# A change to a kernel

A Trainium2 kernel in raw Bass. Each change is traced through the code before it is run; then its result is given, and at the end why.

## The inputs

From the reference program:

~~~python
kernel_name = 'mk_hybrid_d1_jaxref_r8_a42d21'
~~~

The reference program's inputs, by name, type and shape:

~~~text
L0_attn_a_u: float32 [16, 256, 128]
L0_attn_a_W_in: float32 [548, 128]
L0_attn_a_conv_w: float32 [288, 1, 4]
L0_attn_a_conv_b: float32 [288]
L0_attn_a_dt_bias: float32 [4]
L0_attn_a_A_log: float32 [4]
L0_attn_a_D: float32 [4]
L0_attn_a_norm_w: float32 [256]
L0_attn_a_W_out: float32 [128, 256]
L0_attn_b_Win: float32 [512, 128]
L0_attn_b_A_log: float32 [256, 16]
L0_attn_b_WB: float32 [16, 128]
L0_attn_b_WC: float32 [16, 128]
L0_attn_b_Wdt: float32 [256, 128]
L0_attn_b_bdt: float32 [256]
L0_attn_b_dt_bias: float32 [256]
L0_attn_b_gamma: float32 [256]
L0_attn_b_beta: float32 [256]
L0_attn_b_Wout: float32 [128, 256]
L0_ffn_wqkv: float32 [2, 128, 1536]
L0_ffn_q_scale: float32 [2, 64]
L0_ffn_k_scale: float32 [2, 64]
L0_ffn_wo: float32 [2, 512, 128]
L0_ffn_ln_g: float32 [2, 128]
L0_ffn_ln_b: float32 [2, 128]
L0_ffn_w1: float32 [2, 128, 682]
L0_ffn_b1: float32 [2, 682]
L0_ffn_w2: float32 [2, 341, 128]
L0_ffn_b2: float32 [2, 128]
~~~

## The kernel

This version passes the check below. Parts that the changes do not touch are left out, as marked.

~~~python
import numpy as np
import concourse.bass as bass
from concourse import mybir
from contextlib import ExitStack
D, SEQ, BATCH = 128, 256, 16
NT = 2 * SEQ
PAIRS = BATCH // 2
NTOK = BATCH * SEQ
HEADS, DH, WINDOW, DEPTH = 8, 64, 64, 2
INNER = HEADS * DH
HID = 341
HID_TILES = [(0, 128), (128, 128), (256, HID - 256)]
DI = 256
NS = 16
SSD_HEADS = 4
CONV = 4
# ... lines 17 to 20 left out
LN_UNSCALE = 16 * float(np.log(2.0))
NORM_CLIP = 1e12
EPS = 1e-5
def layout(sizes):
    at, out = 0, {}
    for name, n in sizes:
        out[name] = (at, n)
        at += n
# ... lines 29 to 35 stand in the diff
REST, N_REST = layout(
    [("rotary", 2 * 4 * DH)]
    + [(f"{name}{l}", n) for l in range(DEPTH) for name, n in LAYER]
    + [("b_win", 4 * 128), ("b_wbc", 32), ("b_wdt", 2 * 128), ("b_alog", 2 * NS), ("b_bdt", 2), ("b_dtb", 2),
       ("b_gamma", 2), ("b_beta", 2), ("b_wout", 2 * 128)])
BF, N_BF = layout([("ident16", 128), ("band", 384), ("causal", 384), ("sel", 32 * 128)])
def program(nc, x_in, first_in, rest_in, bf_in, out):
# ... lines 43 to 45 left out
    with ctx:
        def sb(name, shape, dt=f32):
            return ctx.enter_context(nc.sbuf_tensor(name, shape, dt))
        def sem(name):
            return ctx.enter_context(nc.semaphore(name))
        X = sb("X", [128, NTOK])
# ... lines 52 to 54 left out
        def F(name, a=0, b=None, p=128):
            at, n = FIRST[name]
            return first[0:p, at + a:at + (n if b is None else b)]
        def W(name, a=0, b=None, p0=0, p=128):
            at, n = REST[name]
            return rest[p0:p, at + a:at + (n if b is None else b)]
        def T16(name, a=0, b=None, p=128):
            at, n = BF[name]
            return tabs16[0:p, at + a:at + (n if b is None else b)]
# ... lines 64 to 66 left out
        def shared(phase, shape):
            at = used.get(phase, 0)
            n = int(np.prod(shape[1:]))
            used[phase] = at + n
            assert used[phase] <= ARENA
            a = arena[0:shape[0], at:at + n]
            if len(shape) == 3:
                a = a.rearrange("p (a b) -> p a b", a=shape[1])
            if len(shape) == 4:
                a = a.rearrange("p (a b c) -> p a b c", a=shape[1], b=shape[2])
            return a
        psum = ctx.enter_context(nc.psum_tensor("psum", [128, 8, 512], f32))
        bank = [psum[:, k, :] for k in range(8)]
        STAT = bank[7]
        XC = sb("XC", [128, NT])
        CEN = sb("CEN", [128, NT])
        LSQ = sb("LSQ", [128, NT])
        LLOG = LRS = LSQ
        LRS2 = sb("LRS2", [128, NT])
        CEN2 = sb("CEN2", [128, NT])
        LSQ2 = sb("LSQ2", [128, NT])
        ln_in = sem("ln_in")
        ln_mean = sem("ln_mean")
        ln_cen = sem("ln_cen")
        ln_sq = sem("ln_sq")
        ln_var = sem("ln_var")
# ... lines 93 to 122 stand in the diff
        dt_bias_b = sb("dt_bias_b", [128, 2])
        out_bias_b = sb("out_bias_b", [128, 1])
        tab = sb("tab", [128, DEPTH, 2, 4, DH])
        b1f = sb("b1f", [128, DEPTH, 6])
        in_first = sem("in_first")
        in_x = sem("in_x")
        in_rest = sem("in_rest")
        pre_a = sem("pre_a")
        pre_aexp = sem("pre_aexp")
        pre_ps = sem("pre_ps")
        pre_fold = sem("pre_fold")
        pre_b = sem("pre_b")
        XN = sb("XN", [128, 2, SEQ + CONV - 1])
        ZS = shared("ssd", [128, 2, NT])
# ... lines 137 to 151 stand in the diff
        a_sp = sem("a_sp")
        a_spd = sem("a_spd")
        a_adt1 = sem("a_adt1")
        a_adt = sem("a_adt")
        a_xtp = sem("a_xtp")
        a_xt = sem("a_xt")
        a_cb = sem("a_cb")
        a_am = sem("a_am")
        a_seg = sem("a_seg")
        a_lm = sem("a_lm")
        a_mm = sem("a_mm")
        a_y = sem("a_y")
        a_yd = sem("a_yd")
        a_yg = sem("a_yg")
        a_ysq = sem("a_ysq")
        a_ms = sem("a_ms")
        a_log = sem("a_log")
        a_rs = sem("a_rs")
        a_yn = sem("a_yn")
        a_out = sem("a_out")
        a_x = sem("a_x")
# ... lines 173 to 176 left out
        OT = shared("layers", [128, 4, NT])
# ... lines 178 to 191 left out
        GE = shared("layers", [128, 3, NT])
        S_BANK, P_BANK, O_BANK = (0, 1), 2, 4
        QK_BANK = (5, 6)
# ... lines 195 to 296 left out
        LN_A, LN_M = 0, PAIRS
        class Slot:
            def __init__(self, eng, ph, i, j, last=None):
                self.eng, self.ph, self.i, self.j = eng, ph, i, j
                last = j if last is None else last
# ... lines 302 to 308 left out
            def side(self, m=0):
# ... lines 310 to 313 left out
            def tokens(self, m):
                at = (self.j + m) % PAIRS * NT
                return bass.ds(self.i * (2 * NT) + at, NT) if self.looped else slice(at, at + NT)
            def wait(self, semaphore, per, n, slot=0):
                self.count(semaphore, 2 * per, per * (SLOTS * self.ph + self.j + slot) + n)
# ... lines 319 to 343 left out
        class Turn:
# ... lines 345 to 350 left out
            def wait(self, semaphore, per, n, pair=0):
                const = per * (self.j + pair) + n
                if self.looped:
                    assert const > 0
                    self.eng.wait_ge(semaphore, self.i * (2 * per) + const)
                elif const > 0:
                    self.eng.wait_ge(semaphore, const)
            def tokens(self, m):
                at = (self.j + m) * NT
                return bass.ds(self.i * (2 * NT) + at, NT) if self.looped else slice(at, at + NT)
        def pairs(eng, turn):
            turn(Turn(eng, 0, -1))
            turn(Turn(eng, 0, 0))
            with eng.Fori(0, PAIRS // 2 - 1) as i:
                for j in (1, 2):
                    turn(Turn(eng, i, j))
            turn(Turn(eng, 0, PAIRS - 1))
            turn(Turn(eng, 0, PAIRS))
# ... lines 369 to 375 left out
        def _(sp_):
            sp_.dma_start(first[:, :], first_in).then_inc(in_first, 16)
            sp_.dma_start(X[:, :], x_in).then_inc(in_x, 16)
            sp_.dma_start(tabs16[:, :], bf_in).then_inc(in_first, 16)
            sp_.dma_start(rest[:, :], rest_in).then_inc(in_rest, 16)
            with sp_.Fori(0, PAIRS) as i:
                sp_.wait_ge(f_x, i + (PAIRS + 1))
                sp_.dma_start(out[:, bass.ds(i * NT, NT)], X[:, bass.ds(i * NT, NT)]).then_inc(out_done, 16)
            sp_.wait_ge(out_done, 16 * PAIRS)
# ... lines 385 to 401 stand in the diff
                for n in range(8):
                    part = n % 2
                    k.wait(f_prod, 8, n + 1, slot=1)
                    nc.gpsimd.tensor_tensor(CQ[:, part, :], CQ[:, part, :], SQN[:, part, :], ALU.add).then_inc(f_rope, 1)
                    k.wait(f_rope, 8, n + 1, slot=1)
                    k.wait(f_sc, 8, n + 1, slot=1)
                    heads = CQ[:, part, :].rearrange("p (h d) -> p h d", d=DH)
                    nc.gpsimd.tensor_tensor(heads, heads, SC[:, part, :].unsqueeze(2).to_broadcast([128, HEADS, DH]),
                                            ALU.mult).then_inc(f_qk, 1)
            def layers_pool(ph):
                passes(pool, ph, pool_slot)
            pool.wait_ge(a_x, PAIRS)
            layers_pool(0)
            def pool_turn(t):
                for k in range(STEPS):
                    if t.states:
# ... lines 418 to 421 left out
                        nc.gpsimd.tensor_tensor(WU[:, k % DEEP, :], RG[:, k % DEEP, :], U[t.j % 2][:, k % 2, :],
                                                ALU.mult).then_inc(m_wu, 1)
                    if not t.after:
                        continue
                    if k == 20:
                        t.wait(m_ln, 1, 1, pair=1)
                        t.wait(m_lost, 1, 1, pair=1)
                        nc.gpsimd.tensor_tensor(LV[:, :, :], LV[:, :, :], AV[:, :, :], ALU.subtract).then_inc(m_l1p, 1)
                    if k == 22:
                        t.wait(m_l1p, 1, 1, pair=1)
                        t.wait(m_max, 2, 2, pair=1)
                        nc.gpsimd.tensor_tensor(LV[:, :, :], LV[:, :, :], PV[:, :, :], ALU.add).then_inc(m_dt, 1)
                    if k == 26:
# ... lines 435 to 437 left out
                        nc.gpsimd.tensor_tensor(U[(t.j + 1) % 2][:, :, :], LV[:, :, :], XI[:, :, :], ALU.mult).then_inc(m_u, 1)
            pairs(pool, pool_turn)
            pool.wait_ge(m_x, PAIRS)
            layers_pool(1)
        @block.tensor
        def _(pe):
# ... lines 444 to 513 stand in the diff
                for g in range(2):
                    for m, (at, size) in enumerate(HID_TILES):
                        mm(bank[0][0:size, 8 * l + 3 * g + m:8 * l + 3 * g + m + 1],
                           W(f"w1{l}", HID * g + at, HID * g + at + size), W(f"lb{l}"), start=True, stop=True)
            for k in range(2):
                last = mm(bank[0][:, 16:17], W("b_wout", 128 * k, 128 * k + 128), W("b_beta", k, k + 1),
                          start=k == 0, stop=k == 1)
            last.then_inc(pre_ps, 1)
            pe.wait_ge(pre_b, 1)
            def scores(k, m, u):
# ... lines 524 to 526 left out
                s, rows = bank[S_BANK[u % 2]], slice(64 * (h % 2), 64 * (h % 2) + 64)
# ... lines 528 to 533 left out
            def flip(k, m, u):
                k.wait(f_p, 16, u + 1, slot=m)
                k.wait(f_pta if u % 2 else f_ptd, 8, (u + 1) // 2, slot=m)
                for c in range(3):
                    last = nc.tensor.transpose(bank[P_BANK][:, 128 * c:128 * c + 128],
                                               P[:, u % 2, 128 * c:128 * c + 128], F("ident"))
                last.then_inc(f_ptp, 1)
# ... lines 541 to 552 left out
            def out_projection(k, half):
# ... lines 554 to 558 left out
                for j in (2 * half, 2 * half + 1):
                    last = mm(STAT, W(f"wo{l}", 128 * j, 128 * j + 128), OT[:, j, :], start=j == 0, stop=j == 3)
# ... lines 561 to 568 left out
            def hidden(k, half, m, done):
                at, size = HID_TILES[m]
# ... lines 571 to 589 left out
            def down_projection(k, m):
                size = HID_TILES[m][1]
                k.wait(f_ga, 3, max(m, 1) + 1, slot=-1)
                last = mm(STAT, W(f"w2{k.layer(-1)}", 128 * m, 128 * m + 128, p=size), GE[0:size, m, :],
# ... lines 594 to 677 left out
            def half_sum(k, weight, source, done):
                last = mm(STAT, weight(k), source[:, k, :], start=k == 0, stop=k == 1)
# ... lines 680 to 728 left out
            def pe_turn(t):
# ... lines 730 to 734 left out
                for k in range(STEPS):
# ... lines 736 to 744 left out
                    if t.states:
# ... lines 746 to 748 left out
                        mm(ACC_BANK[k % 2], F("ident"), PC[:, k % DEEP, :], start=k < 2, stop=k >= STEPS - 2).then_inc(m_acc, 1)
            pairs(pe, pe_turn)
            layers_pe(1)
        @block.scalar
        def _(act):
            A = nc.scalar.activation
            EXP_LN = "natural_log_exp_and_others"
            nc.scalar.preload_act_table_set(EXP_LN)
# ... lines 757 to 793 stand in the diff
                k.wait(f_ptp, 16, u - 1, slot=m)
                s = bank[S_BANK[u % 2]]
                A(P[:, u % 2, 64:256], s[:, 0:192], ACT.Exp, bias=NB[:, u % 2, 0:1], accum_out=LS[:, u % 2, 0:1])
                A(P[:, u % 2, 256:384], s[:, 256:384], ACT.Exp, bias=NB[:, u % 2, 1:2],
                  accum_out=LS[:, u % 2, 1:2]).then_inc(f_exp, 1)
            def flipped_act(k, m, u):
                k.wait(f_ptp, 16, u + 1, slot=m)
                k.wait(f_pv, 16, u - 1, slot=m)
                A(PT[:, 0, :], bank[P_BANK][:, 0:384], ACT.Copy).then_inc(f_pta, 1)
            def output(k, m, u):
# ... lines 804 to 807 left out
                A(OT[:, j, SEQ * b:SEQ * b + SEQ], bank[O_BANK][:, 0:256], ACT.Copy).then_inc(f_oe, 1)
            def square_centred(norm, wait, centred, square):
                wait(norm.cen)
                A(square, centred, ACT.Square).then_inc(norm.sq, 1)
            def inverse_root(norm, wait, variance, root):
                wait(norm.var)
                A(root, variance, ACT.Ln, bias=eps_col[:, :]).then_inc(norm.log, 1)
                wait(norm.log)
                A(root, root, ACT.Exp, scale=-0.5).then_inc(norm.rs, 1)
            def gelus(k):
                for m, (at, size) in enumerate(HID_TILES):
                    k.wait(f_g, 3, m + 1, slot=-1)
                    A(GE[0:size, m, :], HID_BANK[1][m][0:size, :], ACT.Gelu,
                      bias=b1f[0:size, k.layer(-1), 3 + m:4 + m]).then_inc(f_ge, 1)
                nc.scalar.preload_act_table_set(EXP_LN)
            def squares(k, m, n):
                k.wait(f_pj, 8, n + 1, slot=m)
                k.wait(f_rope, 8, n - 1, slot=m)
                A(SQN[:, n % 2, :], bank[QK_BANK[n % 2]], ACT.Square).then_inc(f_sq, 1)
            def values(k, tt):
                k.wait(f_vp, 4, tt + 1, slot=1)
                A(VT[k.side(1)][:, tt, :], V_BANK, ACT.Copy).then_inc(f_v, 1)
            def norms(k, m, n):
                k.wait(f_ss, 8, n + 1, slot=m)
                A(SL[:, n % 2, :], SS[:, n % 2, :], ACT.Ln, bias=floor_col[:, :], scale=SS_SCALE).then_inc(f_sl, 1)
                k.wait(f_sl, 8, n + 1, slot=m)
                A(SR[:, n % 2, :], SL[:, n % 2, :], ACT.Exp, bias=unscale_col[:, :], scale=-0.5).then_inc(f_sr, 1)
            def features(k, m, n):
                tt, part = divmod(n, 2)
# ... lines 837 to 887 left out
            def act_beginning(t, k):
# ... lines 889 to 916 left out
                elif k in (28, 30):
                    part = (k - 26) // 2
# ... lines 919 to 930 left out
            def act_turn(t):
                for k in range(STEPS):
                    if t.states:
# ... lines 934 to 938 left out
                        A(RG[:, k % DEEP, :], d, ACT.Sigmoid, bias=sg_bias[:, c:c + 1], scale=-1.0).then_inc(m_rg, 1)
                        t.wait(m_hs, 2 * STEPS, 2 * (k + 1 - DEEP))
                        A(AB[:, k % DEEP, :], d, ACT.Tanh, bias=th_bias[:, c:c + 1], scale=-0.5).then_inc(m_ab, 1)
# ... lines 942 to 953 left out
        def _(dve):
            v = nc.vector
            TT, TS, STT = v.tensor_tensor, v.tensor_scalar, v.scalar_tensor_tensor
            v.memset(eps_col[:, :], EPS)
            v.memset(floor_col[:, :], SS_FLOOR)
            v.memset(unscale_col[:, :], LN_UNSCALE)
            v.memset(XN[:, :, 0:CONV - 1], 0.0)
            v.memset(HA[:, :], 0.0)
            v.memset(HF[:, :], 0.0)
            v.memset(P[:, :, :], 0.0)
# ... lines 964 to 1027 stand in the diff
                for g in range(2):
                    for m, (at, size) in enumerate(HID_TILES):
                        c = 3 * g + m
                        TT(b1f[0:size, l, c:c + 1], bank[0][0:size, 8 * l + c:8 * l + c + 1],
                           W(f"b1{l}", c, c + 1, p=size), ALU.add)
                TS(W(f"w1{l}"), W(f"w1{l}"), W(f"lg{l}"), None, ALU.mult)
                for t in range(2):
                    TT(tab[:, l, t, :, :].rearrange("p a d -> p (a d)"), W("rotary", 4 * DH * t, 4 * DH * t + 4 * DH),
                       W(f"qks{l}"), ALU.mult)
# ... lines 1037 to 1042 left out
            TS(th_bias[:, :], W("b_alog"), -0.5, float(0.5 * np.log(2.0)), ALU.mult, ALU.add).then_inc(pre_b, 1)
            dve.wait_ge(pre_b, 1)
            dve.wait_ge(a_x, PAIRS)
            def shifted(src, dst, done):
                TS(dst[0:64, :], src[0:64, :], 1.0, None, ALU.mult)
                TS(dst[64:128, :].rearrange("p (b t) -> p b t", b=2)[:, :, 1:],
                   src[64:128, :].rearrange("p (b t) -> p b t", b=2)[:, :, 0:SEQ - 1], 1.0, None, ALU.mult).then_inc(done, 1)
# ... lines 1050 to 1054 left out
            def probabilities(k, m, u):
                k.wait(f_exp, 16, u + 1, slot=m)
                v.reciprocal(RC[:, u % 2, :], LS[:, u % 2, :]).then_inc(f_rc, 1)
                k.wait(f_rc, 16, u + 1, slot=m)
                TS(P[:, u % 2, 64:256], P[:, u % 2, 64:256], RC[:, u % 2, 0:1], None, ALU.mult)
                TS(P[:, u % 2, 256:384], P[:, u % 2, 256:384], RC[:, u % 2, 1:2], None, ALU.mult).then_inc(f_p, 1)
            def flipped_dve(k, m, u):
                k.wait(f_ptp, 16, u + 1, slot=m)
                k.wait(f_pv, 16, u - 1, slot=m)
                v.tensor_copy(PT[:, 1, :], bank[P_BANK][:, 0:384]).then_inc(f_ptd, 1)
# ... lines 1065 to 1082 left out
            def after_feed_forward(k):
# ... lines 1084 to 1086 left out
                if k.layer(-1) == DEPTH - 1:
                    k.wait(f_r2, 1, 1, slot=-1)
                    xs = X[:, k.tokens(-1)]
# ... lines 1090 to 1098 left out
            def products(k, m, n):
                tt, part = divmod(n, 2)
# ... lines 1101 to 1266 left out
def shape_tables():
    p = np.arange(128)
    one = np.ones((128, 128), np.float32)
    le = (p[:, None] <= p[None, :]).astype(np.float32)
    strict = (p[:, None] > p[None, :]).astype(np.float32)
    half = np.arange(0, DH, 2, dtype=np.float32)
# ... lines 1273 to 1276 left out
    scale = base[None, :] ** ((t.astype(np.float64) - SEQ // 2) / (WINDOW // 2))[:, None]
# ... lines 1278 to 1291 left out
    causal = np.concatenate([le > 0, np.ones((128, 128), bool), le > 0], 1)
    sel = np.zeros((128, 32, 128), np.float32)
    for s in range(32):
        for part in range(3):
# ... lines 1296 to 1301 left out
    for name, (at, n) in sizes.items():
# ... lines 1303 to 1305 left out
def kernel(**inputs):
# ... lines 1307 to 1309 left out
    g = {k: np.asarray(a) for k, a in inputs.items()}
    x = np.ascontiguousarray(g["L0_attn_a_u"].transpose(2, 0, 1).reshape(D, NTOK))
    f, r, b = shape_tables()
    A = {k[10:]: a for k, a in g.items() if k.startswith("L0_attn_a_")}
    B = {k[10:]: a for k, a in g.items() if k.startswith("L0_attn_b_")}
    L = {k[7:]: a for k, a in g.items() if k.startswith("L0_ffn_")}
    def cols(a, n):
# ... lines 1317 to 1323 stand in the diff
    for l in range(DEPTH):
        b1 = np.zeros((2, 3 * 128), np.float32)
        b1[:, :HID] = L["b1"][l].reshape(2, HID)
        w2 = np.zeros((3 * 128, D), np.float32)
        w2[:HID] = L["w2"][l]
        qs, ks = L["q_scale"][l], L["k_scale"][l]
        r.update({
            f"wqkv{l}": L["wqkv"][l], f"wo{l}": cols(L["wo"][l], 4),
            f"w1{l}": L["w1"][l], f"w2{l}": cols(w2, 3), f"b1{l}": b1.reshape(6, 128).T, f"b2{l}": L["b2"][l][:, None],
            f"lg{l}": L["ln_g"][l][:, None], f"lb{l}": L["ln_b"][l][:, None],
            f"qks{l}": np.tile(np.concatenate([qs, ks, np.roll(qs, DH // 2), np.roll(ks, DH // 2)])[None, :], (128, 1))})
# ... lines 1335 to 1347 left out
~~~

## The check

Each version is built for the chip and then run in the instruction-level simulator with its race detector on. The run must end, and the outputs must be finite and agree with the reference within bounds. A version can fail by a data race, a semaphore race, a deadlock, NaN or inf, wrong values, a read of memory that it has not written, or a refusal by the build. The simulator fills memory that was never written with NaN and refuses most reads of bytes that still belong to an earlier tile.

## Change 1, to the kernel above

~~~diff
--- before.py
+++ after.py
@@ -29,7 +29,7 @@
     return out, at
 FIRST, N_FIRST = layout([
     ("ident", 128), ("mean128", 128), ("mean256", 128), ("ones", 128), ("le", 128), ("strict", 256),
-    ("a_win", 548), ("a_convw", CONV * 288), ("a_convb", 2), ("a_convb_bc", 2), ("a_dtb", 16),
+    ("a_win", 548), ("a_convw", CONV * 288), ("a_convb", 2), ("a_convb_bc", 1), ("a_dtb", 16),
     ("a_alog", 16), ("a_d", 2), ("a_normw", 2), ("a_wout", 2 * 128)])
 LAYER = [("wqkv", 3 * INNER), ("wo", 4 * 128), ("w1", 2 * HID), ("w2", 3 * 128),
          ("b1", 6), ("b2", 1), ("lg", 1), ("lb", 1), ("qks", 4 * DH)]
@@ -93,30 +93,12 @@
         ln_log = sem("ln_log")
         ln_rs = sem("ln_rs")
         ln_out = sem("ln_out")
-        def ln_pe(pe, n, src):
-            pe.wait_ge(ln_in, n + 1)
-            nc.tensor.matmul(STAT, F("mean128"), src, start=True, stop=True).then_inc(ln_mean, 1)
-            pe.wait_ge(ln_sq, n + 1)
-            nc.tensor.matmul(STAT, F("mean128"), LSQ[:, :], start=True, stop=True).then_inc(ln_var, 1)
-        def ln_act(act, n):
-            act.wait_ge(ln_cen, n + 1)
-            nc.scalar.activation(LSQ[:, :], CEN[:, :], ACT.Square).then_inc(ln_sq, 1)
-            act.wait_ge(ln_var, n + 1)
-            nc.scalar.activation(LLOG[:, :], STAT, ACT.Ln, bias=eps_col[:, :]).then_inc(ln_log, 1)
-            act.wait_ge(ln_log, n + 1)
-            nc.scalar.activation(LRS[:, :], LLOG[:, :], ACT.Exp, scale=-0.5).then_inc(ln_rs, 1)
-        def ln_dve(dve, n, src, dst):
-            dve.wait_ge(ln_mean, n + 1)
-            nc.vector.tensor_tensor(CEN[:, :], src, STAT, ALU.subtract).then_inc(ln_cen, 1)
-            dve.wait_ge(ln_rs, n + 1)
-            dve.wait_ge(ln_cen, n + 1)
-            nc.vector.tensor_tensor(dst, pair(CEN), pair(LRS), ALU.mult).then_inc(ln_out, 1)
         def pair(t):
             return t[:, :].rearrange("p (b t) -> p b t", b=2)
         eps_col = sb("eps_col", [128, 1])
         floor_col = sb("floor_col", [128, 1])
         unscale_col = sb("unscale_col", [128, 1])
-        convW = sb("convW", [128, CONV, 288])
+        convW = sb("convW", [128, CONV, 304])
         a_exp = sb("a_exp", [128, 16])
         sg_bias = sb("sg_bias", [128, 2 * NS])
         th_bias = sb("th_bias", [128, 2 * NS])
@@ -137,15 +119,17 @@
         Y = shared("ssd", [128, 2, NT])
         YS = shared("ssd", [128, 2, NT])
         used["mamba"] = used["ssd"]
-        XA = shared("ssd", [128, 2, NT])
-        BA = shared("ssd", [NS, NT])
-        CA = shared("ssd", [NS, NT])
-        sp = sb("sp", [128, 10, 16])
-        adt = sb("adt", [128, 16])
+        ZA = [ZS, shared("ssd", [128, 2, NT])]
+        XA = [shared("ssd", [128, 2, NT]) for _ in range(2)]
+        BA = [shared("ssd", [NS, NT]) for _ in range(2)]
+        CA = [shared("ssd", [NS, NT]) for _ in range(2)]
+        sp = sb("sp", [128, 8, 16])
+        adt = sb("adt", [128, 2, 16])
+        SEG_BANK, Y_BANK, CB_BANK, X_BANK = (bank[0], bank[1]), (bank[2], bank[3]), bank[4], (bank[6], bank[5])
         AM = sb("AM", [128, 2, 3, 128])
         LM = shared("ssd", [128, 2, 384])
         MM = shared("ssd", [128, 2, 384])
-        XT = shared("ssd", [128, 4, DI])
+        XT = [shared("ssd", [128, 4, DI]) for _ in range(2)]
         a_z = sem("a_z")
         a_dt = sem("a_dt")
         a_act = sem("a_act")
@@ -385,17 +369,19 @@
         @block.gpsimd
         def _(pool):
             pool.wait_ge(in_first, 32)
-            with pool.Fori(0, PAIRS) as i:
-                pool.wait_ge(a_adt, i + 1)
+            def pool_heads(t):
+                if not t.states:
+                    return
+                t.wait(a_adt, 1, 1)
                 for q in range(8):
                     b, h = divmod(q, SSD_HEADS)
-                    if q >= 2:
-                        pool.wait_ge(a_seg, i * 8 + (q - 1))
-                    a = adt[:, :].rearrange("p (b t h) -> p b t h", b=2, t=2)[:, b, :, h:h + 1]
+                    t.wait(a_seg, 8, q - 1)
+                    a = adt[:, t.j % 2, :].rearrange("p (b t h) -> p b t h", b=2, t=2)[:, b, :, h:h + 1]
                     nc.gpsimd.tensor_tensor(AM[:, q % 2, 0:2, :], F("strict").rearrange("p (t s) -> p t s", t=2),
                                             a.to_broadcast([128, 2, 128]), ALU.mult)
                     nc.gpsimd.tensor_tensor(AM[:, q % 2, 2, :], F("ones"), a[:, 1, :].to_broadcast([128, 128]),
                                             ALU.mult).then_inc(a_am, 1)
+            pairs(pool, pool_heads)
             def pool_slot(k):
                 if not k.pre:
                     return
@@ -444,70 +430,115 @@
             mm = nc.tensor.matmul
             pe.wait_ge(in_first, 32)
             pe.wait_ge(pre_a, 1)
-            with pe.Fori(0, PAIRS) as i:
-                ln_pe(pe, i + LN_A, XC[:, :])
-                pe.wait_ge(ln_out, i + (LN_A + 1))
-                for tt in range(4):
-                    b, t = divmod(tt, 2)
-                    last = mm(bank[5][:, 4 * tt:4 * tt + 4], XN[:, b, 3 + 128 * t:131 + 128 * t],
-                              F("a_win", 544, 548), start=True, stop=True)
-                last.then_inc(a_dt, 1)
-                for k in range(2):
-                    for c in range(CONV):
-                        last = mm(bank[2 + k][:, :], convW[:, c, 128 * k:128 * k + 128], XN[:, :, c:c + SEQ],
-                                  start=c == 0, stop=c == CONV - 1)
+            def segsum(t, q):
+                seg = SEG_BANK[q % 2]
+                t.wait(a_am, 8, q + 1)
+                t.wait(a_lm, 8, q - 1)
+                mm(seg[:, 0:384], T16("ident16"), T16("causal"), start=True, stop=False)
+                mm(seg[:, 0:128], AM[:, q % 2, 0, :], F("le"), start=False, stop=False)
+                mm(seg[:, 128:256], AM[:, q % 2, 0, :], F("ones"), start=False, stop=False)
+                mm(seg[:, 128:256], AM[:, q % 2, 2, :], F("le"), start=False, stop=False)
+                mm(seg[:, 256:384], AM[:, q % 2, 1, :], F("le"), start=False, stop=True).then_inc(a_seg, 1)
+            def c_times_b(t, b):
+                ba, ca = BA[t.j % 2], CA[t.j % 2]
+                t.wait(a_act, 6, 4)
+                t.wait(a_mm, 8, 4 * b)
+                mm(CB_BANK[:, 0:256], ba[:, SEQ * b:SEQ * b + 128], ca[:, SEQ * b:SEQ * b + SEQ], start=True, stop=True)
+                mm(CB_BANK[:, 256:384], ba[:, SEQ * b + 128:SEQ * b + SEQ], ca[:, SEQ * b + 128:SEQ * b + SEQ],
+                   start=True, stop=True).then_inc(a_cb, 1)
+            def head_out(t, q):
+                b, h = divmod(q, SSD_HEADS)
+                t.wait(a_mm, 8, q + 1)
+                if q == 0:
+                    t.wait(a_xt, 4, 4)
+                    t.wait(a_yd, 2, 2, pair=-1)
+                y = Y_BANK[h // 2][64 * (h % 2):64 * (h % 2) + 64, :]
+                xh = XT[t.j % 2][:, :, DH * h:DH * h + DH]
+                mm(y[:, SEQ * b:SEQ * b + SEQ], xh[:, 2 * b, :], MM[:, q % 2, 0:256], start=True, stop=False)
+                mm(y[:, SEQ * b + 128:SEQ * b + SEQ], xh[:, 2 * b + 1, :], MM[:, q % 2, 256:384],
+                   start=False, stop=True).then_inc(a_y, 1)
+            def conv(t, columns, dst, first_tap):
+                for c in (first_tap, first_tap + 1):
+                    last = mm(dst, convW[:, c, columns], XN[:, :, c:c + SEQ], start=c == 0, stop=c == CONV - 1)
+                if first_tap:
                     last.then_inc(a_z, 1)
-                for k, dst in ((0, bank[4]), (1, bank[6])):
-                    for c in range(CONV):
-                        last = mm(dst[0:NS, :], convW[:, c, 256 + NS * k:256 + NS * (k + 1)], XN[:, :, c:c + SEQ],
-                                  start=c == 0, stop=c == CONV - 1)
-                    last.then_inc(a_z, 1)
-                for k in range(2):
-                    mm(bank[k][:, :], F("a_win", 128 * k, 128 * k + 128), XN[:, :, 3:3 + SEQ],
-                       start=True, stop=True).then_inc(a_z, 1)
-                pe.wait_ge(a_act, i * 6 + 4)
-                for tt in range(4):
-                    for k in range(2):
-                        last = nc.tensor.transpose(bank[2 + tt // 2][:, 256 * (tt % 2) + 128 * k:256 * (tt % 2) + 128 * k + 128],
-                                                   XA[:, k, 128 * tt:128 * tt + 128], F("ident"))
+            def a_pe_beginning(t, h):
+                if h == 1:
+                    t.wait(ln_in, 1, 1, pair=1)
+                    t.wait(a_xt, 4, 4)
+                    mm(X_BANK[1], F("mean128"), XC[:, :], start=True, stop=True).then_inc(ln_mean, 1)
+                elif h == 4:
+                    t.wait(ln_sq, 1, 1, pair=1)
+                    mm(X_BANK[1], F("mean128"), LSQ[:, :], start=True, stop=True).then_inc(ln_var, 1)
+                elif h == 6:
+                    t.wait(ln_out, 1, 1, pair=1)
+                    for tt in range(4):
+                        b, tile = divmod(tt, 2)
+                        last = mm(X_BANK[1][:, 4 * tt:4 * tt + 4], XN[:, b, 3 + 128 * tile:131 + 128 * tile],
+                                  F("a_win", 544, 548), start=True, stop=True)
+                    last.then_inc(a_dt, 1)
+                    conv(t, slice(0, 128), X_BANK[0], 0)
+                elif h == 7:
+                    conv(t, slice(0, 128), X_BANK[0], 2)
+                elif h == 8:
+                    t.wait(a_spd, 2, 1, pair=1)
+                    conv(t, slice(128, 256), X_BANK[1], 0)
+                elif h == 9:
+                    conv(t, slice(128, 256), X_BANK[1], 2)
+                elif h == 11:
+                    t.wait(a_act, 6, 1, pair=1)
+                    conv(t, slice(256, 304), X_BANK[0][0:48, :], 0)
+                    conv(t, slice(256, 304), X_BANK[0][0:48, :], 2)
+                elif h == 12:
+                    t.wait(a_act, 6, 2, pair=1)
+                    t.wait(a_x, 1, 1, pair=-1)
+                    for half, dst in enumerate((X_BANK[1], STAT)):
+                        mm(dst, F("a_win", 128 * half, 128 * half + 128), XN[:, :, 3:3 + SEQ],
+                           start=True, stop=True).then_inc(a_z, 1)
+                elif h in (14, 15):
+                    part = h - 14
+                    t.wait(a_act, 6, (4, 5)[part], pair=1)
+                    for tt in (2 * part, 2 * part + 1):
+                        for k in range(2):
+                            at = 256 * (tt % 2) + 128 * k
+                            last = nc.tensor.transpose(X_BANK[part][:, at:at + 128],
+                                                       XA[(t.j + 1) % 2][:, k, 128 * tt:128 * tt + 128], F("ident"))
                     last.then_inc(a_xtp, 1)
-                pe.wait_ge(a_act, i * 6 + 6)
-                pe.wait_ge(a_xt, i * 4 + 4)
-                def segsum(q):
-                    seg = bank[q % 2]
-                    pe.wait_ge(a_am, i * 8 + (q + 1))
-                    if q >= 2:
-                        pe.wait_ge(a_lm, i * 8 + (q - 1))
-                    mm(seg[:, 0:384], T16("ident16"), T16("causal"), start=True, stop=False)
-                    mm(seg[:, 0:128], AM[:, q % 2, 0, :], F("le"), start=False, stop=False)
-                    mm(seg[:, 128:256], AM[:, q % 2, 0, :], F("ones"), start=False, stop=False)
-                    mm(seg[:, 128:256], AM[:, q % 2, 2, :], F("le"), start=False, stop=False)
-                    mm(seg[:, 256:384], AM[:, q % 2, 1, :], F("le"), start=False, stop=True).then_inc(a_seg, 1)
-                def head_out(q):
-                    b, h = divmod(q, SSD_HEADS)
-                    pe.wait_ge(a_mm, i * 8 + (q + 1))
-                    y = bank[2 + h // 2][64 * (h % 2):64 * (h % 2) + 64, :]
-                    xh = XT[:, :, DH * h:DH * h + DH]
-                    mm(y[:, SEQ * b:SEQ * b + SEQ], xh[:, 2 * b, :], MM[:, q % 2, 0:256], start=True, stop=False)
-                    mm(y[:, SEQ * b + 128:SEQ * b + SEQ], xh[:, 2 * b + 1, :], MM[:, q % 2, 256:384],
-                       start=False, stop=True).then_inc(a_y, 1)
-                for b, cb in ((0, bank[4]), (1, bank[6])):
-                    mm(cb[:, 0:256], BA[:, SEQ * b:SEQ * b + 128], CA[:, SEQ * b:SEQ * b + SEQ], start=True, stop=True)
-                    mm(cb[:, 256:384], BA[:, SEQ * b + 128:SEQ * b + SEQ], CA[:, SEQ * b + 128:SEQ * b + SEQ],
-                       start=True, stop=True).then_inc(a_cb, 1)
-                segsum(0)
-                for q in range(8):
-                    if q < 7:
-                        segsum(q + 1)
-                    head_out(q)
-                pe.wait_ge(a_ysq, i * 2 + 2)
-                for k in range(2):
-                    last = mm(STAT, F("mean256"), YS[:, k, :], start=k == 0, stop=k == 1)
-                last.then_inc(a_ms, 1)
-                pe.wait_ge(a_yn, i * 2 + 2)
-                for k in range(2):
-                    last = mm(STAT, F("a_wout", 128 * k, 128 * k + 128), Y[:, k, :], start=k == 0, stop=k == 1)
-                last.then_inc(a_out, 1)
+            def a_pe_ending(t, h):
+                if h in (3, 4):
+                    half = h - 3
+                    t.wait(a_ysq, 2, half + 1, pair=-1)
+                    if half == 0:
+                        t.wait(a_act, 6, 6)
+                    last = mm(STAT, F("mean256"), YS[:, half, :], start=half == 0, stop=half == 1)
+                    if half:
+                        last.then_inc(a_ms, 1)
+                elif h in (8, 9):
+                    half = h - 8
+                    t.wait(a_yn, 2, half + 1, pair=-1)
+                    t.wait(a_log, 1, 1, pair=-1)
+                    last = mm(STAT, F("a_wout", 128 * half, 128 * half + 128), Y[:, half, :], start=half == 0, stop=half == 1)
+                    if half:
+                        last.then_inc(a_out, 1)
+            def a_pe_turn(t):
+                for h in range(16):
+                    if t.states and h % 2 == 0:
+                        if h == 0:
+                            c_times_b(t, 0)
+                            segsum(t, 0)
+                        if h == 8:
+                            c_times_b(t, 1)
+                        if h < 14:
+                            segsum(t, h // 2 + 1)
+                    if t.before:
+                        a_pe_ending(t, h)
+                    if t.after:
+                        a_pe_beginning(t, h)
+                    if t.states and h % 2 and h >= 3:
+                        head_out(t, (h - 3) // 2)
+                if t.states:
+                    head_out(t, 7)
+            pairs(pe, a_pe_turn)
             pe.wait_ge(in_rest, 16)
             pe.wait_ge(a_x, PAIRS)
             for l in range(DEPTH):
@@ -757,37 +788,60 @@
             act.wait_ge(in_first, 32)
             A(a_exp[:, :], F("a_alog"), ACT.Exp).then_inc(pre_aexp, 1)
             act.wait_ge(pre_a, 1)
-            with act.Fori(0, PAIRS) as i:
-                nc.scalar.preload_act_table_set(EXP_LN)
-                ln_act(act, i + LN_A)
-                act.wait_ge(a_spd, i * 2 + 1)
-                A(sp[:, 1, :], sp[:, 0, :], ACT.Abs).then_inc(a_sp, 1)
-                act.wait_ge(a_sp, i * 3 + 1)
-                A(sp[:, 2, :], sp[:, 1, :], ACT.Exp, scale=-1.0).then_inc(a_sp, 1)
-                act.wait_ge(a_spd, i * 2 + 2)
-                A(sp[:, 4, :], sp[:, 3, :], ACT.Ln).then_inc(a_sp, 1)
-                for k in range(2):
-                    act.wait_ge(a_z, i * 6 + (k + 1))
-                    A(XA[:, k, :], bank[2 + k][:, :], ACT.Silu, bias=F("a_convb", k, k + 1)).then_inc(a_act, 1)
-                for k, (dst, src) in enumerate(((BA, bank[4]), (CA, bank[6]))):
-                    act.wait_ge(a_z, i * 6 + (k + 3))
-                    A(dst[:, :], src[0:NS, :], ACT.Silu, bias=F("a_convb_bc", k, k + 1, p=NS)).then_inc(a_act, 1)
-                for k in range(2):
-                    act.wait_ge(a_z, i * 6 + (k + 5))
-                    A(ZS[:, k, :], bank[k][:, :], ACT.Silu).then_inc(a_act, 1)
-                nc.scalar.preload_act_table_set(EXP_LN)
-                for q in range(8):
-                    act.wait_ge(a_seg, i * 8 + (q + 1))
-                    if q >= 2:
-                        act.wait_ge(a_mm, i * 8 + (q - 1))
-                    A(LM[:, q % 2, :], bank[q % 2][:, 0:384], ACT.Exp).then_inc(a_lm, 1)
-                for k in range(2):
-                    act.wait_ge(a_yg, i * 2 + (k + 1))
-                    A(YS[:, k, :], Y[:, k, :], ACT.Square).then_inc(a_ysq, 1)
-                act.wait_ge(a_ms, i + 1)
-                A(LLOG[:, :], STAT, ACT.Ln, bias=eps_col[:, :]).then_inc(a_log, 1)
-                act.wait_ge(a_log, i + 1)
-                A(LRS[:, :], LLOG[:, :], ACT.Exp, scale=-0.5).then_inc(a_rs, 1)
+            def a_act_ending(t, h):
+                if h == 2:
+                    for half in range(2):
+                        t.wait(a_yg, 2, half + 1, pair=-1)
+                        A(YS[:, half, :], Y[:, half, :], ACT.Square).then_inc(a_ysq, 1)
+                elif h == 6:
+                    t.wait(a_ms, 1, 1, pair=-1)
+                    A(LRS2[:, :], STAT, ACT.Ln, bias=eps_col[:, :]).then_inc(a_log, 1)
+                    t.wait(a_log, 1, 1, pair=-1)
+                    A(LRS2[:, :], LRS2[:, :], ACT.Exp, scale=-0.5).then_inc(a_rs, 1)
+            def a_act_beginning(t, h):
+                side = (t.j + 1) % 2
+                if h == 3:
+                    t.wait(ln_cen, 1, 1, pair=1)
+                    A(LSQ[:, :], CEN[:, :], ACT.Square).then_inc(ln_sq, 1)
+                elif h == 5:
+                    t.wait(ln_var, 1, 1, pair=1)
+                    A(LLOG[:, :], X_BANK[1], ACT.Ln, bias=eps_col[:, :]).then_inc(ln_log, 1)
+                    t.wait(ln_log, 1, 1, pair=1)
+                    A(LRS[:, :], LLOG[:, :], ACT.Exp, scale=-0.5).then_inc(ln_rs, 1)
+                elif h == 8:
+                    t.wait(a_spd, 2, 1, pair=1)
+                    A(sp[:, 1, :], sp[:, 0, :], ACT.Abs).then_inc(a_sp, 1)
+                    t.wait(a_sp, 3, 1, pair=1)
+                    A(sp[:, 2, :], sp[:, 1, :], ACT.Exp, scale=-1.0).then_inc(a_sp, 1)
+                elif h == 10:
+                    t.wait(a_spd, 2, 2, pair=1)
+                    A(sp[:, 4, :], sp[:, 3, :], ACT.Ln).then_inc(a_sp, 1)
+                    for k in range(2):
+                        t.wait(a_z, 5, k + 1, pair=1)
+                        A(XA[side][:, k, :], X_BANK[k], ACT.Silu, bias=F("a_convb", k, k + 1)).then_inc(a_act, 1)
+                    nc.scalar.preload_act_table_set(EXP_LN)
+                elif h == 13:
+                    for k, dst in enumerate((BA, CA)):
+                        t.wait(a_z, 5, 3, pair=1)
+                        rows = slice(32 * k, 32 * k + NS)
+                        A(dst[side][:, :], X_BANK[0][rows, :], ACT.Silu, bias=F("a_convb_bc")[rows, :]).then_inc(a_act, 1)
+                    for k in range(2):
+                        t.wait(a_z, 5, k + 4, pair=1)
+                        A(ZA[side][:, k, :], (X_BANK[1], STAT)[k], ACT.Silu).then_inc(a_act, 1)
+                    nc.scalar.preload_act_table_set(EXP_LN)
+            def a_act_turn(t):
+                for h in range(16):
+                    if t.states and h % 2 == 0:
+                        q = h // 2
+                        t.wait(a_seg, 8, q + 1)
+                        t.wait(a_mm, 8, q - 1)
+                        A(LM[:, q % 2, :], SEG_BANK[q % 2][:, 0:384], ACT.Exp).then_inc(a_lm, 1)
+                    if t.before:
+                        a_act_ending(t, h)
+                    if t.after:
+                        a_act_beginning(t, h)
+            nc.scalar.preload_act_table_set(EXP_LN)
+            pairs(act, a_act_turn)
             act.wait_ge(pre_b, 1)
             def exponentials(k, m, u):
                 k.wait(f_nb, 16, u + 1, slot=m)
@@ -964,64 +1018,84 @@
             dve.wait_ge(in_first, 32)
             dve.wait_ge(pre_aexp, 1)
             for c in range(CONV):
-                last = TT(convW[:, c, :], F("a_win", 256, 544), F("a_convw", 288 * c, 288 * c + 288), ALU.mult)
+                TT(convW[:, c, 0:272], F("a_win", 256, 528), F("a_convw", 288 * c, 288 * c + 272), ALU.mult)
+                TT(convW[:, c, 288:304], F("a_win", 528, 544), F("a_convw", 288 * c + 272, 288 * c + 288), ALU.mult)
+                v.memset(convW[:, c, 272:288], 0.0)
             for k in range(2):
                 last = TS(F("a_wout", 128 * k, 128 * k + 128), F("a_wout", 128 * k, 128 * k + 128),
                           F("a_normw", k, k + 1), None, ALU.mult)
             last.then_inc(pre_a, 1)
             dve.wait_ge(in_x, 16)
             dve.wait_ge(pre_a, 1)
-            with dve.Fori(0, PAIRS) as i:
-                xs = X[:, bass.ds(i * NT, NT)]
-                v.tensor_copy(XC[:, :], xs).then_inc(ln_in, 1)
-                dve.wait_ge(ln_in, i + (LN_A + 1))
-                ln_dve(dve, i + LN_A, XC[:, :], XN[:, :, CONV - 1:])
-                dve.wait_ge(a_dt, i + 1)
-                TT(sp[:, 0, :], bank[5][:, 0:16], F("a_dtb"), ALU.add).then_inc(a_spd, 1)
-                dve.wait_ge(a_sp, i * 3 + 2)
-                TS(sp[:, 3, :], sp[:, 2, :], 1.0, None, ALU.add).then_inc(a_spd, 1)
-                dve.wait_ge(a_spd, i * 2 + 2)
-                TS(sp[:, 5, :], sp[:, 3, :], -1.0, None, ALU.add).then_inc(a_adt1, 1)
-                dve.wait_ge(a_adt1, i * 7 + 1)
-                TS(sp[:, 6, :], sp[:, 5, :], 0.0, None, ALU.is_equal).then_inc(a_adt1, 1)
-                dve.wait_ge(a_adt1, i * 7 + 2)
-                dve.wait_ge(a_sp, i * 3 + 3)
-                TT(sp[:, 5, :], sp[:, 5, :], sp[:, 6, :], ALU.add)
-                TT(sp[:, 4, :], sp[:, 4, :], sp[:, 6, :], ALU.add).then_inc(a_adt1, 1)
-                dve.wait_ge(a_adt1, i * 7 + 3)
-                v.reciprocal(sp[:, 7, :], sp[:, 5, :])
-                TT(sp[:, 4, :], sp[:, 4, :], sp[:, 2, :], ALU.mult).then_inc(a_adt1, 1)
-                dve.wait_ge(a_adt1, i * 7 + 4)
-                TT(sp[:, 4, :], sp[:, 4, :], sp[:, 7, :], ALU.mult).then_inc(a_adt1, 1)
-                dve.wait_ge(a_adt1, i * 7 + 5)
-                STT(sp[:, 8, :], sp[:, 0, :], 0.0, sp[:, 4, :], ALU.max, ALU.add).then_inc(a_adt1, 1)
-                dve.wait_ge(a_adt1, i * 7 + 6)
-                STT(adt[:, :], sp[:, 8, :], -1.0, a_exp[:, :], ALU.mult, ALU.mult).then_inc(a_adt, 1)
-                v.tensor_copy(sp[:, 9, :], sp[:, 8, :]).then_inc(a_adt1, 1)
-                dve.wait_ge(a_adt1, i * 7 + 7)
-                for tt in range(4):
-                    dve.wait_ge(a_xtp, i * 4 + (2 * (tt // 2) + 2))
-                    TT(XT[:, tt, :].rearrange("p (h d) -> p h d", h=SSD_HEADS),
-                       bank[2 + tt // 2][:, 256 * (tt % 2):256 * (tt % 2) + 256].rearrange("p (h d) -> p h d", h=SSD_HEADS),
-                       sp[:, 9, 4 * tt:4 * tt + 4].unsqueeze(2).to_broadcast([128, SSD_HEADS, DH]), ALU.mult).then_inc(a_xt, 1)
-                dve.wait_ge(a_cb, i * 2 + 2)
-                for q in range(8):
-                    dve.wait_ge(a_lm, i * 8 + (q + 1))
-                    if q >= 2:
-                        dve.wait_ge(a_y, i * 8 + (q - 1))
-                    TT(MM[:, q % 2, :], LM[:, q % 2, :], bank[4 + 2 * (q // 4)][:, 0:384], ALU.mult).then_inc(a_mm, 1)
-                dve.wait_ge(a_y, i * 8 + 8)
-                for k in range(2):
-                    STT(Y[:, k, :], XA[:, k, :], F("a_d", k, k + 1), bank[2 + k][:, :], ALU.mult, ALU.add).then_inc(a_yd, 1)
-                for k in range(2):
-                    dve.wait_ge(a_yd, i * 2 + (k + 1))
-                    TT(Y[:, k, :], Y[:, k, :], ZS[:, k, :], ALU.mult).then_inc(a_yg, 1)
-                dve.wait_ge(a_rs, i + 1)
-                for k in range(2):
-                    dve.wait_ge(a_yg, i * 2 + (k + 1))
-                    TT(Y[:, k, :], Y[:, k, :], LRS[:, :], ALU.mult).then_inc(a_yn, 1)
-                dve.wait_ge(a_out, i + 1)
-                TT(xs, xs, STAT, ALU.add).then_inc(a_x, 1)
+            def a_dve_ending(t, h):
+                if h == 0:
+                    t.wait(a_y, 8, 8, pair=-1)
+                    for k in range(2):
+                        STT(Y[:, k, :], XA[(t.j - 1) % 2][:, k, :], F("a_d", k, k + 1), Y_BANK[k], ALU.mult, ALU.add).then_inc(a_yd, 1)
+                elif h == 1:
+                    for k in range(2):
+                        t.wait(a_yd, 2, k + 1, pair=-1)
+                        TT(Y[:, k, :], Y[:, k, :], ZA[(t.j - 1) % 2][:, k, :], ALU.mult).then_inc(a_yg, 1)
+                elif h == 7:
+                    t.wait(a_rs, 1, 1, pair=-1)
+                    for k in range(2):
+                        t.wait(a_yg, 2, k + 1, pair=-1)
+                        TT(Y[:, k, :], Y[:, k, :], LRS2[:, :], ALU.mult).then_inc(a_yn, 1)
+                elif h == 10:
+                    xs = X[:, t.tokens(-1)]
+                    t.wait(a_out, 1, 1, pair=-1)
+                    TT(xs, xs, STAT, ALU.add).then_inc(a_x, 1)
+            def a_dve_beginning(t, h):
+                side = (t.j + 1) % 2
+                if h == 0:
+                    t.wait(ln_cen, 1, 1)
+                    TS(XC[:, :], X[:, t.tokens(1)], 1.0, None, ALU.mult).then_inc(ln_in, 1)
+                elif h == 2:
+                    t.wait(ln_mean, 1, 1, pair=1)
+                    t.wait(ln_in, 1, 1, pair=1)
+                    TT(CEN[:, :], XC[:, :], X_BANK[1], ALU.subtract).then_inc(ln_cen, 1)
+                elif h == 6:
+                    t.wait(ln_rs, 1, 1, pair=1)
+                    t.wait(ln_cen, 1, 1, pair=1)
+                    t.wait(a_z, 5, 5)
+                    TT(XN[:, :, CONV - 1:], pair(CEN), pair(LRS), ALU.mult).then_inc(ln_out, 1)
+                elif h == 7:
+                    t.wait(a_dt, 1, 1, pair=1)
+                    TT(sp[:, 0, :], X_BANK[1][:, 0:16], F("a_dtb"), ALU.add).then_inc(a_spd, 1)
+                elif h == 9:
+                    t.wait(a_sp, 3, 2, pair=1)
+                    TS(sp[:, 3, :], sp[:, 2, :], 1.0, None, ALU.add).then_inc(a_spd, 1)
+                elif h == 11:
+                    t.wait(a_spd, 2, 2, pair=1)
+                    STT(sp[:, 5, :], sp[:, 3, :], -1.0, sp[:, 2, :], ALU.add, ALU.subtract).then_inc(a_adt1, 1)
+                    t.wait(a_adt1, 3, 1, pair=1)
+                    t.wait(a_sp, 3, 3, pair=1)
+                    TT(sp[:, 6, :], sp[:, 4, :], sp[:, 5, :], ALU.subtract).then_inc(a_adt1, 1)
+                    t.wait(a_adt1, 3, 2, pair=1)
+                    STT(sp[:, 7, :], sp[:, 0, :], 0.0, sp[:, 6, :], ALU.max, ALU.add).then_inc(a_adt1, 1)
+                    t.wait(a_adt1, 3, 3, pair=1)
+                    STT(adt[:, side, :], sp[:, 7, :], -1.0, a_exp[:, :], ALU.mult, ALU.mult).then_inc(a_adt, 1)
+                elif h == 15:
+                    for tt in range(4):
+                        t.wait(a_xtp, 2, tt // 2 + 1, pair=1)
+                        at = 256 * (tt % 2)
+                        TT(XT[side][:, tt, :].rearrange("p (h d) -> p h d", h=SSD_HEADS),
+                           X_BANK[tt // 2][:, at:at + 256].rearrange("p (h d) -> p h d", h=SSD_HEADS),
+                           sp[:, 7, 4 * tt:4 * tt + 4].unsqueeze(2).to_broadcast([128, SSD_HEADS, DH]), ALU.mult).then_inc(a_xt, 1)
+            def a_dve_turn(t):
+                for h in range(16):
+                    if t.states and h % 2 == 0:
+                        q = h // 2
+                        t.wait(a_cb, 2, q // 4 + 1)
+                        t.wait(a_lm, 8, q + 1)
+                        t.wait(a_y, 8, q - 1)
+                        TT(MM[:, q % 2, :], LM[:, q % 2, :], CB_BANK[:, 0:384], ALU.mult).then_inc(a_mm, 1)
+                    if t.before:
+                        a_dve_ending(t, h)
+                    if t.after:
+                        a_dve_beginning(t, h)
+            pairs(dve, a_dve_turn)
+            dve.wait_ge(a_x, PAIRS)
             dve.wait_ge(in_rest, 16)
             dve.wait_ge(pre_ps, 1)
             for l in range(DEPTH):
@@ -1317,7 +1391,7 @@
         return a.reshape(n, 128, -1).transpose(1, 0, 2).reshape(128, -1)
     f.update({
         "a_win": A["W_in"].T, "a_convw": np.tile(A["conv_w"][:, 0, :].T.reshape(1, -1), (128, 1)),
-        "a_convb": cols(A["conv_b"][:256, None], 2), "a_convb_bc": A["conv_b"][256:].reshape(2, NS).T,
+        "a_convb": cols(A["conv_b"][:256, None], 2), "a_convb_bc": np.pad(A["conv_b"][256:].reshape(2, NS), ((0, 0), (0, 32 - NS))).reshape(64, 1),
         "a_dtb": np.tile(A["dt_bias"][None, :], (128, 4)), "a_alog": np.tile(A["A_log"][None, :], (128, 4)),
         "a_d": cols(np.repeat(A["D"], DH)[:, None], 2), "a_normw": cols(A["norm_w"][:, None], 2),
         "a_wout": cols(A["W_out"].T, 2)})
~~~

### Trace

1. The hunks in the diff's order.
 - `a_convb_bc` goes from 2 columns to 1.
 - `ln_pe`, `ln_act`, `ln_dve` are removed, and `convW` widens to 304 columns.
 - `ZA`, `XA`, `BA`, `CA`, `XT`, `adt` become two-sided, `sp` shrinks to 8 rows, and bank names are added: SEG 0/1, Y 2/3, CB 4, X 6/5; STAT stays bank 7.
 - Pool's SSD loop becomes `pool_heads` under `pairs`.
 - PE's loop becomes `a_pe_turn`, with beginnings for pair j+1, heads for pair j and endings for pair j-1.
 - ACT and DVE follow the same form, with `LRS2` for the ending's root.
 - `convW` is built in three pieces per tap, with a gap of zeros at 272:288.
 - The host pads `a_convb_bc` to 64 rows.

2. The turn schedule. `pairs` issues j = -1, 0, three trips of j = 1, 2 (turns 1 to 6), then 7 and 8. The flags `states`, `before`, `after` are set on left-out lines. Pair 7's ending can only be in turn 8, since `t.tokens(-1)` at j = 8 gives offset 7*NT. Pair 0's beginning must be in turn -1. A wait is for `per * (j + pair) + n`, plus `i * 2 * per` in the loop, with no cap in the printed body.

3. Do the looped asserts hold at j = 1? `a_lm, 8, q - 1` gives 8 - 1 = 7; `a_mm, 8, 4 * b` gives 8; `a_yd, 2, 2, pair=-1` gives 2; `a_x, 1, 1, pair=-1` gives 1. All are positive, so the build assertion is satisfied.

4. Are the convolution's operands legal and written? Columns 0:272 come from `a_win` 256:528, the C columns land at 288:304, and 272:288 is memset. The 48-column product puts B in rows 0..15 and C in rows 32..47. ACT reads PSUM from row 32, a quadrant start. The padded bias column holds B at 0..15 and C at 32..47, which matches `rows`. The `pre_a` increment is on a later DVE instruction of the same in-order engine.

5. The increments per pair: `a_z` gets one from each of conv 0, conv 1 and the 48-row conv (only when `first_tap` is 2), then two from the gates, 5 in all. ACT waits for k+1, 3, k+4, which agree. `a_act` gets XA twice, BA, CA, ZA twice: 6. `a_sp` 3, `a_spd` 2, `a_adt1` 3, `a_xtp` 2, `a_xt` 4 agree with their multipliers.

6. Can bank 5 (`X_BANK[1]`) be overwritten early? The mean product waits for `a_xt` 4j+4, the last read of the previous transposes. The variance product waits for `ln_sq`, which follows `ln_cen`. The dt product waits for `ln_out`, after `ln_rs` and so after the Ln read. Conv 1 waits for `a_spd` 1, the gate product for `a_act` 2, and the transposes for `a_act` 5. Bank 6: the 48-row conv waits for `a_act` 1, the transposes for `a_act` 4, and the next conv 0 comes after the `a_xt` wait. These accesses are ordered.

7. Are the heads ordered? At turn j, q = 4, `c_times_b(t, 1)` waits for `a_mm` 8j+4, so CB's first use has been read. MM for q = 3 needs `a_y` 8j+2, given by `head_out(1)` at h = 5, before h = 8 on PE. `head_out(0)` waits for `a_yd` 2j, the reads of banks 2 and 3 by the previous pair. XC is rewritten only after `ln_cen` j+1, and XN only after `a_z` 5j+5. No cycle or race appears here.

8. STAT (bank 7) carries three things: the second gate of pair j+1, the mean square of pair j-1, and the projection of pair j-1. The gate write at h = 12 waits for `a_x` at value j, closing it against the earlier projection. The next turn's mean square must follow ACT's read of that gate, hence in `a_pe_ending` at h = 3: `t.wait(a_ysq, 2, half + 1, pair=-1)` and `if half == 0: t.wait(a_act, 6, 6)`.
 - Turn 1: 6*1 + 6 = 12. Pairs 0 and 1 have given 12 by then.
 - Turn 6 (i = 2, j = 2): 2*12 + 12 + 6 = 42, given by pairs 0 to 6.
 - Turn 7: 48, given by pairs 0 to 7.
 - Turn 8: 6*8 + 6 = 54.

9. Can `a_act` reach 54? All its printed increments are in `a_act_beginning`, run for pairs j+1. Were `after` true at j = 7, a ninth pair would be begun: `t.tokens(1)` would be 8*NT = 4096, past X's 4096 columns. So eight beginnings give 48. Could later ACT code add six? After `pairs(act, a_act_turn)` ACT waits for `pre_b`, which DVE gives only after `dve.wait_ge(a_x, PAIRS)`. The eighth `a_x` comes from DVE's turn 8 at h = 10, behind `a_out`, which PE gives after this very wait. The wait has no `t.states` guard, and the constant is unlooped and positive, so it is issued.

10. The chain at the end: PE stands at `a_act >= 54` with the value 48. ACT at h = 6 waits for `a_ms`, which PE does not give. DVE at h = 7 waits for `a_rs`. Pool waits for `a_x` at PAIRS, and SP for `f_x`. Every engine is held.

11. Remaining places: `sp[:, 7, :]` is read by DVE's own XT multiplies before its next write. The `adt` side being written was last read by Pool in turn j-1, before the `a_seg`, `a_lm` chain DVE has waited on. The arena's size is on a left-out line, so the total of the `ssd` shapes cannot be compared with it.

12. Weighing: the overlaps traced are closed by waits, and the one certain fault is PE's turn 8 wait for 54 against a supply of 48. It holds on every schedule and comes before any output is written. The forecast is a hang at the end of the first phase, with the unseen arena bound the main remaining doubt.

Verdict before the run: it deadlocks (chance of passing: 3 in 100).

### Result

The version deadlocked.

~~~text
DeadlockException: Deadlock detected!
simulate(): machine quiescent with 25 timeline(s) still parked — deadlock:
  core 0 I-10974: parked on SemWait { wait: SyncWait { sync_type: semaphore, id: 134, ant_name: Some("a_ms"), wait_mode: sem_ge_imm, wait_value: Some(8), wait_reg: None }, receive_overhead_ns: 8 }
  core 0 I-17074: parked on SemWait { wait: SyncWait { sync_type: semaphore, id: 136, ant_name: Some("a_rs"), wait_mode: sem_ge_imm, wait_value: Some(8), wait_reg: None }, receive_overhead_ns: 11 }
  core 0 I-223: parked on SemWait { wait: SyncWait { sync_type: semaphore, id: 139, ant_name: Some("a_x"), wait_mode: sem_ge_imm, wait_value: Some(8), wait_reg: None }, receive_overhead_ns: 8 }
[cut]
~~~

## Trying a fix

Steps 8 to 10 found it: `a_act` cannot reach 54 in turn 8. The printed parks at 8 are ACT's `a_ms`, DVE's `a_rs` and Pool's `a_x`; PE's line is cut. Only turns with `t.states` have a gate to await; no other ending wait lacks `pair=-1`.

~~~diff
--- before.py
+++ after.py
@@ -509,5 +509,5 @@
                     half = h - 3
                     t.wait(a_ysq, 2, half + 1, pair=-1)
-                    if half == 0:
+                    if half == 0 and t.states:
                         t.wait(a_act, 6, 6)
                     last = mm(STAT, F("mean256"), YS[:, half, :], start=half == 0, stop=half == 1)
~~~

Turn 7 still waits for 48, which covers the last gate read from STAT. Turn 8 follows no new gate, so it needs no such wait, and PE can give `a_ms`, then `a_out`. The flag is set on left-out lines, likely true for turns 0 to 7. No count or space changes. The main risk is a fault in the later phases or in the values, which the hang kept from view; the other printed waits recount well. Chance of passing: 86 in 100.

The patched version passed the check.

The run confirms that skipping the wait in turn 8 removes the deadlock, and that nothing later fails the check; the patched version was not run on a chip. The patch cures the fault. It adds no order and gives up no overlap or part of the change. The wait could also stand in `a_pe_turn`, in the `t.states` branch for even `h`, at `h` 0 or 2 and so before the mean square; this was not run. The flag's value rested on left-out lines, as the forecast says.

## Why change 1 failed

The deciding rule comes from the code: a `wait_ge` above the total of all increments never passes. Before the change, PE's `pe.wait_ge(a_act, i * 6 + 6)` stood inside `pe.Fori(0, PAIRS)`, so its largest demand equalled the supply of eight pairs. A chip would hang too (not run), as the Trainium skill's page on debugging hangs lists unsatisfiable semaphore waits as a cause.

The trace in hindsight. The forecast was right. Steps 8 and 9 decided it, and the printed waits of ACT, DVE and Pool agree with step 10's chain; those of PE and SP are not printed. Steps 2 and 9 rest on left-out lines for the flags `states`, `before` and `after`; the result and the repair through `t.states` agree with their inference. The doubt about the arena's total in step 12 is settled, since the version built and reached the simulator, and the patched version passed.

To carry over. When a loop is turned into a software pipeline, compute every wait of the drain turn and compare it with the total that all turns increment. In the drain turn a wait on the current pair needs a guard, since no such pair exists there.
